# A change to a kernel

A Trainium2 kernel in raw Bass. Each change is traced through the code before it is run; then its result is given, and at the end why.

## The inputs

From the reference program:

~~~python
kernel_name = 'mk_prb_d1_jaxref_r8_cf0fcd'
_drawn_inputs = setup_inputs
def setup_inputs(seed: int=0):
    np.random.seed(seed)
    _w = jnp.asarray
    def _L0_attn_setup():
        import jax, jax.numpy as jnp
        import numpy as np
        N_HEAD = 16
        NEG_INF = jnp.finfo(jnp.float32).min
        key = jax.random.key(seed)
        k1, k2, k3, k4 = jax.random.split(key, 4)
        B, T, C = (4, 256, 128)
        x = jax.random.normal(k1, (B, T, C), dtype=jnp.float32)
        w_attn = jax.random.normal(k2, (C, 3 * C), dtype=jnp.float32) * C ** (-0.5)
        w_proj = jax.random.normal(k3, (C, C), dtype=jnp.float32) * C ** (-0.5)
        decay_raw = jax.random.normal(k4, (N_HEAD,), dtype=jnp.float32)
        return {'x': x, 'w_attn': w_attn, 'w_proj': w_proj, 'decay_raw': decay_raw}
    _L0_attn_in = _L0_attn_setup()
    def _L0_ffn_setup():
        import jax, jax.numpy as jnp
        import numpy as np
        B, T, D = (2, 256, 128)
        E, DFF, TOPK = (8, 512, 2)
        TEMPERATURE = 1.0
        key = jax.random.key(seed)
        k_x, k_w1, k_w2, k_r = jax.random.split(key, 4)
        x = jax.random.normal(k_x, (B, T, D), dtype=jnp.float32)
        W1 = jax.random.normal(k_w1, (E, DFF, D), dtype=jnp.float32) * 0.02
        W2 = jax.random.normal(k_w2, (E, D, DFF), dtype=jnp.float32) * 0.02
        Wr = jax.random.normal(k_r, (E, D), dtype=jnp.float32) * 0.02
        return {'x': x, 'W1': W1, 'W2': W2, 'Wr': Wr}
    _L0_ffn_in = _L0_ffn_setup()
    _d = {'L0_attn_x': _L0_attn_in['x'], 'L0_attn_w_attn': _L0_attn_in['w_attn'], 'L0_attn_w_proj': _L0_attn_in['w_proj'], 'L0_attn_decay_raw': _L0_attn_in['decay_raw'], 'L0_ffn_W1': _L0_ffn_in['W1'], 'L0_ffn_W2': _L0_ffn_in['W2'], 'L0_ffn_Wr': _L0_ffn_in['Wr']}
    _x0 = _d['L0_attn_x']
    _d['L0_attn_x'] = jax.random.normal(jax.random.fold_in(jax.random.key(seed), 1), (8, 512, 128), dtype=_x0.dtype)
    del _x0
    return _d
def setup_inputs(seed=0):
    import zlib
    import numpy as np
    out = dict(_drawn_inputs(seed))
    spreads = {}
    factors = {}
    for name, (base, spread) in spreads.items():
        noise = np.random.default_rng([zlib.crc32(name.encode()), seed]).standard_normal(out[name].shape)
        drawn = base * np.exp(spread * noise) if base else spread * noise
        out[name] = jnp.asarray(drawn.astype(out[name].dtype))
    for name, factor in factors.items():
        out[name] = (out[name] * factor).astype(out[name].dtype)
    return out
~~~

## The kernel

This version passes the check below. Parts that the changes do not touch are left out, as marked.

~~~python
from contextlib import ExitStack
import concourse.bass as bass
from concourse import mybir
F32 = mybir.dt.float32
F32R = mybir.dt.float32r
I32 = mybir.dt.int32
U32 = mybir.dt.uint32
BF16 = mybir.dt.bfloat16
ALU = mybir.AluOpType
ACT = mybir.ActivationFunctionType
AX = mybir.AxisListType
P = 128
BATCH, SEQ, C = 8, 512, 128
HEADS = 16
HD = C // HEADS
QUADS = 4
QROWS = P // QUADS
GROUPS = HEADS // QUADS
NGROUP = BATCH * GROUPS
TILES = SEQ // P
NTILE = BATCH * TILES
EXPERTS, DFF = 8, 512
FT = DFF // P
EPS = 1e-5
SCALE = float(HD) ** -0.5
NEG = -3.0e38
KINDS = 6
HEAD_ROWS = KINDS * HD
STRIP = 2 * QROWS
UNITS = 10
P1_TILES = (((0, 3),), ((0, 2), (384, 0)), ((0, 1), (256, 1)), ((0, 3),), ((0, 2), (384, 0)))
DVE_BATCHES, POOL_BATCHES = (0, 1, 3, 4, 6, 7), (2, 5)
ROUTE = {2: {0: ("R1",), 1: ("R2",), 3: ("R3",)},
         3: {0: ("R4",), 1: ("R5",), 3: ("R6",)},
         4: {0: ("R7", "GX"), 1: ("CT",), 3: ("R8",)},
         5: {0: ("R9",), 3: ("R10",)},
         6: {0: ("R11",), 3: ("R12",)},
         7: {0: ("R13",), 3: ("R14",)},
         8: {0: ("R15",)},
         11: {0: ("R16",)},
         12: {0: ("R17",)}}
FIRST_SEND_SLOT = 8
ALL_UNITS = UNITS * NGROUP
TOPK = 2
EARLY = {0: (("VL", 12), ("LN", 4), ("LN", 5)),
         1: (("NX", 16), ("VS", 12), ("LC", 4), ("LN", 6), ("LN", 7), ("CZ", 1)),
         2: (("XB", 16), ("XS", 16), ("NX", 20), ("LC", 8), ("LN", 8), ("LN", 9)),
         3: (("VL", 16), ("XB", 20), ("XS", 20), ("VS", 16), ("NX", 24), ("LC", 12), ("LN", 10), ("LN", 11), ("CZ", 2)),
         4: (("VL", 20), ("XB", 24), ("XS", 24), ("VS", 20), ("NX", 28), ("LC", 16), ("LN", 12), ("LN", 13))}
EARLY_1 = (("VL", 24), ("XB", 28), ("XS", 28), ("VS", 24), ("LC", 20), ("LN", 14), ("LN", 15), ("CZ", 3), ("VL", 28),
           ("VS", 28), ("LC", 24), ("LC", 28))
SENDS = 3
SECOND_PICK_SLOT = FIRST_SEND_SLOT + -(-NTILE // SENDS)
SLOTS = (BATCH * SEQ * TOPK + EXPERTS * (P - 1)) // P
RING = 8
ROWS_LAG = 2
ROW = C + 2
TOKEN_ROW = 1 + ROW
NOWHERE = 1 << 20
WIDE = C + EXPERTS
POOL_NORMS = (1, 2, 3)
NORM_PARTS = (slice(0, TILES), slice(TILES, 4 * TILES), slice(4 * TILES, NTILE))
VCOL = HD + 1
VROW = HEADS * VCOL + QROWS - VCOL + 1
ACT_UNITS = 2
FILLS = 8
PICKS_STEP, GAP_STEP = 12, 13
TWO23 = 8388608.0
LAST_SLOT = NGROUP + 5
def score_place(tile, quad):
    pair, strip = quad // 2, quad % 2
    i = {3: 3 * pair, 2: 3 * pair + 1, 0: 3 * pair + 1, 1: 2}[tile]
    return 2 * i + strip, {3: 0, 2: 0, 0: 384, 1: pair * 256}[tile]
def probs_place(tile, quad):
    pair, strip = quad // 2, quad % 2
    if tile == 2:
        return 5 * pair + 4, strip * 256
    return 5 * pair + strip + (0 if tile == 0 else 2), 384 if tile == 3 else 0
def slot_steps(n):
    steps = []
    def step(kind, index, limit, *more):
        if 0 <= index < limit:
            steps.append((kind, index - n, *more))
    def per_batch(kind, phase):
        if (n - phase) % GROUPS == 0:
            b = (n - phase) // GROUPS
            if 0 <= b < BATCH and b >= {"XT": 2, "V": 1}.get(kind, 0 if kind in ("YT", "PJ") else 1):
                steps.append((kind, b * GROUPS - n))
    def route(i):
        for kind in ROUTE.get(n, {}).get(i, ()):
            steps.append((kind, 0))
    def p1(i):
        step("P1", n, NGROUP, i)
        route(i)
        if n == 0:
            steps.extend(EARLY.get(i, ()))
        if n == 1 and i == 0:
            steps.extend((kind, c - n) for kind, c in EARLY_1)
    if n == NGROUP + 1:
        steps.append(("MI", 0))
    step("KD", n + 1, NGROUP)
    step("QD", n + 1, NGROUP)
    p1(0)
    step("TE", n - 1, NGROUP, 0, 2)
    per_batch("KA", -3)
    per_batch("QA", -2)
    per_batch("VR", -2)
    per_batch("V", -1)
    per_batch("YT", 8)
    step("SA", n, NGROUP)
    step("PV", n - 2, NGROUP, 0)
    p1(1)
    per_batch("KR", -3)
    per_batch("QR", -2)
    step("TE", n - 1, NGROUP, 2, 4)
    step("PV", n - 2, NGROUP, 1)
    per_batch("KM", -3)
    per_batch("QM", -2)
    if n == NGROUP + 4:
        steps += [("MD", 0, 1), ("MU", 0, 2)]
    per_batch("PJ", 8)
    if n == NGROUP + 4:
        for s in range(2, SLOTS):
            steps.append(("MD", 0, s))
            if s + 2 < SLOTS:
                steps.append(("MU", 0, s + 1))
    if n == SECOND_PICK_SLOT:
        steps.append(("SR", 0))
    pick = int(n > SECOND_PICK_SLOT)
    first = SENDS * (n - (SECOND_PICK_SLOT + 1 if pick else FIRST_SEND_SLOT))
    if 0 <= first < NTILE:
        steps.append(("SC", 0, pick, first, min(NTILE, first + SENDS)))
    if n < FILLS:
        steps.append(("FL", 0, n))
    p1(2)
    step("TE", n - 1, NGROUP, 4, 6)
    step("PV", n - 2, NGROUP, 2)
    per_batch("KL", -3)
    per_batch("QL", -2)
    p1(3)
    step("TE", n - 1, NGROUP, 6, 8)
    step("PV", n - 2, NGROUP, 3)
    per_batch("KW", -3)
    per_batch("QW", -2)
    per_batch("XT", -4)
    p1(4)
    step("TE", n - 1, NGROUP, 8, 10)
    if n == NGROUP + 2:
        steps.append(("MU", 0, 0))
    step("NT", n - 3, NGROUP)
    if n == NGROUP + 2:
        steps += [("MD", 0, 0), ("MU", 0, 1)]
    if n in (NGROUP - 2, NGROUP - 1, NGROUP):
        steps.append(("WL", 0, n - (NGROUP - 2)))
    return steps
PROLOGUE = [
    ("BN", 0, 0, 0, 4), ("RS", 0, 0), ("NX", 0), ("WU", 18), ("XB", 0), ("KA", 0), ("QA", 0), ("WU", 16),
    ("BN", 0, 1, 4, 16), ("RS", 0, 1), ("NP", 4), ("NP", 8), ("NP", 12),
    ("KR", 0), ("QR", 0), ("KM", 0), ("QM", 0), ("LN", 0), ("LN", 1),
    ("KL", 0), ("QL", 0), ("KW", 0, 0), ("QW", 0, 0), ("KD", 0), ("QD", 0), ("KW", 0, 1), ("QW", 0, 1),
    ("VL", 0), ("XB", 4), ("LN", 2), ("LN", 3), ("CZ", 0),
    ("BN", 0, 2, 16, 20), ("BN", 0, 2, 20, 24), ("VL", 4), ("XB", 8), ("XS", 8),
    ("BN", 0, 2, 24, 28), ("VL", 8), ("XB", 12), ("XS", 12), ("BN", 0, 2, 28, 32), ("RS", 0, 2),
    ("V0", 0), ("VS", 4), ("VS", 8), ("LC", 0)]
MISC_KINDS = ("KA", "QA", "VL", "NT", "YT", "PJ", "CT")
def misc_uses():
    uses = {}
    for kind, d, *_ in PROLOGUE:
        if kind in MISC_KINDS:
            uses[kind, d] = len(uses)
    for n in range(LAST_SLOT):
        for kind, d, *_ in slot_steps(n):
            if kind in MISC_KINDS:
                uses[kind, n + d] = len(uses)
    return uses
MISC = misc_uses()
class At:
    def __init__(self, c):
        self.c = c
    def groups(self, per, more=0):
        return per * self.c + more
    def batches(self, per, more=0):
        return per * (self.c // GROUPS) + more
    def misc(self, kind, more=0):
        return MISC[kind, self.c] + more
    def misc_before(self, kind, groups, more=0):
        return MISC[kind, self.c - groups] + more
    @property
    def g(self):
        return self.c % GROUPS
    def ring(self, size):
        return self.c % size
    @property
    def parity(self):
        return self.c // GROUPS % 2
def run_prologue(steps):
    for kind, d, *more in PROLOGUE:
        if kind in steps:
            steps[kind](At(d), *more)
def run_slots(steps):
    for n in range(LAST_SLOT):
        for kind, d, *more in slot_steps(n):
            if kind in steps:
                steps[kind](At(n + d), *more)
def build(nc, x_in, w_attn, w_proj, decay_raw, w1t, w2t, wrt, out):
    with ExitStack() as ctx:
        def sb(name, shape, dt=F32):
            return ctx.enter_context(nc.sbuf_tensor(name, shape, dt))
        def sem(name):
            return ctx.enter_context(nc.semaphore(name))
        xt_dram = nc.dram_tensor("xt_dram", (BATCH - 2, P, SEQ), F32).ap()
        v_dram = nc.dram_tensor("v_dram", (BATCH - 1, P, TILES * WIDE), F32).ap()
        rows_dram = nc.dram_tensor("rows_dram", (SLOTS * P, ROW), F32).ap()
        k_dram, q_dram = (nc.dram_tensor(name, (2, HEADS * HEAD_ROWS, SEQ), BF16).ap() for name in ("k_dram", "q_dram"))
        picked_dram = nc.dram_tensor("picked_dram", (BATCH * SEQ * TOPK, C), F32).ap()
        ps1 = ctx.enter_context(nc.psum_tensor("ps1", [P, 4, 512], F32))
        psT = ctx.enter_context(nc.psum_tensor("psT", [P, 2, 512], F32))
        psO = ctx.enter_context(nc.psum_tensor("psO", [P, 512], F32))
        psM = ctx.enter_context(nc.psum_tensor("psM", [P, 512], F32))
        ident = sb("ident", [P, P])
        minus_half = sb("minus_half", [P, NTILE])
        w_qkv = sb("w_qkv", [P, 3 * C + EXPERTS])
        w_q = sb("w_q", [P, C])
        wo = sb("wo", [P, C])
        decay = sb("decay", [P, HEADS])
        decay_in = sb("decay_in", [P, HEADS])
        dec_neg = sb("dec_neg", [P, HEADS])
        dec_abs = sb("dec_abs", [P, HEADS])
        dec_exp = sb("dec_exp", [P, HEADS])
        dec_log = sb("dec_log", [P, HEADS])
        wdist = sb("wdist", [P, HEADS, SEQ])
        w2 = wdist[:, HEADS // 2:, :].rearrange("p h s -> p (h s)")
        slot_w1 = [wdist[:, j, :] for j in range(RING)]
        assert RING <= HEADS // 2
        x_all = sb("x_all", [P, NTILE, C])
        xn_all = sb("xn_all", [P, NTILE, TOKEN_ROW])
        mean = sb("mean", [P, NTILE])
        between = sb("between", [P, NTILE])
        var_eps = sb("var_eps", [P, NTILE])
        rstd = sb("rstd", [P, NTILE])
        xt = sb("xt", [P, 2, SEQ])
        values = sb("values", [P, 2, TILES, VROW])
        value_cols = values[:, :, :, 0:HEADS * VCOL].rearrange("p a t (h d) -> p a t h d", d=VCOL)
        v_back = sb("v_back", [P, TILES, WIDE])
        y = sb("y", [P, 2, TILES, C])
        yt = sb("yt", [P, SEQ])
        k_parts, q_parts = (sb(name, [P, 3, SEQ], BF16) for name in ("k_parts", "q_parts"))
        k_rows, q_rows = (sb(name, [P, 4, 2, SEQ], BF16) for name in ("k_rows", "q_rows"))
        row_max = sb("row_max", [P, 2, TILES, QUADS])
        scores = sb("scores", [P, 2, UNITS, SEQ])
        probs = sb("probs", [P, 2, UNITS, SEQ])
        early_part = probs[:, 1].rearrange("p u k -> p (u k)")
        dist, log_dist = early_part[:, 0:SEQ], early_part[:, SEQ:2 * SEQ]
        xt_early = early_part[:, 2 * SEQ:BATCH * SEQ].rearrange("p (b s) -> p b s", s=SEQ)
        stats = early_part[:, BATCH * SEQ:BATCH * SEQ + NTILE * 6].rearrange("p (t k) -> p t k", k=6)
        ones, before = (sb(name, [P, P], BF16) for name in ("ones", "before"))
        logits = sb("logits", [P, NTILE * EXPERTS])
        masked, pick1, pick2, places_f = (
            sb(name, [P, NTILE, EXPERTS]) for name in ("masked", "pick1", "pick2", "places_f"))
        picks = sb("picks", [P, NTILE, EXPERTS], BF16)
        counts = sb("counts", [P, NTILE + 1, EXPERTS])
        picked = probs[:].rearrange("p a u k -> p (a u k)")[:, 0:NTILE * TOPK * C].rearrange(
            "p (t k c) -> p t k c", k=TOPK, c=C)
        hidden_t = scores[:, 0, 0:2, :]
        slot_xt = scores[:, 0, 2, 0:2 * P].rearrange("p (r c) -> p r c", c=P)
        slot_y = [scores[:, 0, 3 + j // TILES, j % TILES * C:(j % TILES + 1) * C] for j in range(RING)]
        row_ring = sb("row_ring", [P, RING, ROW])
        slot_rows = [row_ring[:, j, :] for j in range(RING)]
        row_words = row_ring[:].rearrange("p r k -> p (r k)")
        past = row_words[:, 0:SLOTS * EXPERTS].rearrange("p (s e) -> p s e", e=EXPERTS)
        first_free = SLOTS * EXPERTS
        slot_no, slot_expert = (row_words[:, first_free + k * SLOTS:first_free + (k + 1) * SLOTS] for k in range(2))
        first_free += 2 * SLOTS
        top1, top2, best, gap_exp, place = (row_words[:, first_free + k * NTILE:first_free + (k + 1) * NTILE]
                                            for k in range(5))
        first_free += 5 * NTILE
        empty_row = row_words[:, first_free:first_free + ROW]
        assert first_free + ROW <= RING * ROW
        o_rows = sb("o_rows", [P, 2, SEQ])
        rden = sb("rden", [P, TILES, QUADS])
        rank = sb("rank", [P, EXPERTS])
        gate1 = sb("gate1", [P, NTILE])
        gate2 = sb("gate2", [P, NTILE])
        n_slots = sb("n_slots", [P, EXPERTS])
        ends_a = sb("ends_a", [P, EXPERTS])
        ends_b = sb("ends_b", [P, EXPERTS])
        places = sb("places", [P, TOPK, NTILE], I32)
        row_ids = sb("row_ids", [P, TOPK, NTILE], I32)
        expert_at = sb("expert_at", [P, SLOTS], I32)
        consts_dma = sem("consts_dma")
        first_x_loaded = sem("first_x_loaded")
        x_loaded = [sem(f"x_loaded{n}") for n in range(2)]
        decay_loaded = sem("decay_loaded")
        xt_full = sem("xt_full")
        xt_copied = sem("xt_copied")
        vo_free = sem("vo_free")
        v_stored = [sem(f"v_stored{k}") for k in range(3)]
        v_loaded = sem("v_loaded")
        values_ready = sem("values_ready")
        k_first = sem("k_first")
        q_first = sem("q_first")
        logits_ready = sem("logits_ready")
        w_loaded = sem("w_loaded")
        less_act = sem("less_act")
        pool_consts = sem("pool_consts")
        w_q_ready = sem("w_q_ready")
        decay_ready = sem("decay_ready")
        wdist_ready = sem("wdist_ready")
        wdist_causal = sem("wdist_causal")
        stats_ready = sem("stats_ready")
        var_ready = sem("var_ready")
        rstd_ready = sem("rstd_ready")
        xn_ready = sem("xn_ready")
        xn_pool = sem("xn_pool")
        misc_full = sem("misc_full")
        misc_free = sem("misc_free")
        hi_ready = sem("hi_ready")
        rest_ready = sem("rest_ready")
        mid_ready = sem("mid_ready")
        k_written = sem("k_written")
        q_written = sem("q_written")
        k_loaded = [sem(f"k_loaded{g}") for g in range(GROUPS)]
        q_loaded = [sem(f"q_loaded{g}") for g in range(GROUPS)]
        p1_full = sem("p1_full")
        p1_free = sem("p1_free")
        less_max = sem("less_max")
        turned = sem("turned")
        exp_ready = sem("exp_ready")
        pv_full = sem("pv_full")
        o_ready = sem("o_ready")
        den_ready = sem("den_ready")
        xt_stored = sem("xt_stored")
# ... lines 333 to 339 left out
        rows_sent = sem("rows_sent")
# ... lines 341 to 357 left out
        def xt_start(b):
            return xt[:, b, :] if b < 2 else xt_early[:, b - 2, :]
        def v_stage(b):
            flat = (probs[:, 0].rearrange("p u k -> p (u k)")[:, b * TILES * WIDE:(b + 1) * TILES * WIDE] if b < 6 else
                    o_rows[:].rearrange("p r k -> p (r k)")[:, 0:TILES * WIDE] if b == 6 else
                    y[:].rearrange("p r t c -> p (r t c)")[:, 0:TILES * WIDE])
            return flat.rearrange("p (t k) -> p t k", k=WIDE)
        def wait_staged(eng, b):
            eng.wait_ge(vo_free, b + 1)
            eng.wait_ge(misc_free, MISC["VL", b * GROUPS] + 1)
        def wait_v_stored(eng, last):
            eng.wait_ge(v_stored[0], 16 * 5)
            if last:
                eng.wait_ge(v_stored[1], 16)
                eng.wait_ge(v_stored[2], 16)
        def xt_bank(b):
            return psM[:] if b == 0 else psT[:, b % 2]
        def parts_bank(kind, at):
            return ps1[:, 2] if kind == "QA" and at.c == 0 else psM[:]
        half, w2_rows = EXPERTS * DFF // 2, w2t.rearrange("e (f p) c -> p (e f) c", p=P)
        w2_parts = (
            (w2[:, :half].rearrange("p (f c) -> p f c", c=C), w2_rows[:, :EXPERTS * FT // 2]),
            (w2[:, half:].rearrange("p (f c) -> p f c", c=C), w2_rows[:, EXPERTS * FT // 2:]))
        def add_picked(engine, eng, batches, summed):
            for n, b in enumerate(batches):
                x = x_all[:, b * TILES:(b + 1) * TILES, :]
                eng.wait_ge(picked_loaded[b], 16)
                for k in range(TOPK):
                    engine.tensor_tensor(x, x, picked[:, b * TILES:(b + 1) * TILES, k, :], ALU.add
                                         ).then_inc(summed, 1)
                    eng.wait_ge(summed, TOPK * n + k + 1)
        def part_rows(dst, at, some):
            return dst[at.parity].rearrange("(r k) s -> r k s", k=KINDS)[some]
        def head_rows(at, first):
            if at.c > 0:
                return slice(0, P)
            return slice(0, QROWS) if first == 0 else slice(QROWS, P)
        with nc.Block() as block:
            @block.sync
            def _(sp):
                def x_rows(b):
                    return x_in[b].rearrange("(t p) c -> p t c", p=P)
# ... lines 400 to 402 left out
                sp.dma_start(w_qkv[:, 0:3 * C], w_attn).then_inc(w_loaded, 16)
                for n, (first, end) in enumerate(((1, 4), (4, BATCH))):
                    sp.dma_start(x_all[:, first * TILES:end * TILES, :],
                                 x_in[first:end].rearrange("b (t p) c -> p (b t) c", p=P)).then_inc(x_loaded[n], 16)
                    if n == 0:
                        sp.dma_start(w_qkv[:, 3 * C:], wrt).then_inc(consts_dma, 16)
                sp.dma_start(wo[:], w_proj).then_inc(consts_dma, 16)
                def fill_step(at, n):
                    if n == 0:
                        sp.wait_ge(slot_table, 2)
                    first, end = n * SLOTS // FILLS, (n + 1) * SLOTS // FILLS
                    sp.dma_start(rows_dram[first * P:end * P].rearrange("(s p) c -> p s c", p=P),
                                 empty_row.rearrange("p (s c) -> p s c", s=1).broadcast_to([P, end - first, ROW])
                                 ).then_inc(filled, 16)
                def xt_store(at):
                    b = at.c // GROUPS
                    sp.wait_ge(xt_copied, b + 1)
                    sp.dma_start(xt_dram[b - 2], xt_early[:, b - 2, :]).then_inc(xt_stored, 16)
                def values_store(at):
                    b = at.c // GROUPS
                    wait_staged(sp, b)
                    sp.dma_start(v_dram[b - 1], v_stage(b).rearrange("p t k -> p (t k)")
                                 ).then_inc(v_stored[max(0, b - 5)], 16)
                def values_load(at):
                    if at.c == GROUPS:
                        wait_v_stored(sp, True)
                    else:
                        sp.wait_ge(values_ready, at.batches(1))
                    sp.dma_start(v_back[:].rearrange("p t k -> p (t k)"),
                                 v_dram[bass.ds(at.batches(1, -1), 1)].rearrange("b p s -> p (b s)")
                                 ).then_inc(v_loaded, 16)
                def keys_write(at, part=1):
                    sp.wait_ge(misc_free, at.misc("KA", 1))
                    some = head_rows(at, part)
                    rows = part_rows(k_dram, at, some)
                    for first, n in ((0, 3), (3, 2), (5, 1)):
                        sp.dma_start(rows[:, first:first + n], k_parts[some, 0:n]
                                     ).then_inc(k_written if part else k_first, 16)
                def queries_write(at, part=1):
                    sp.wait_ge(misc_free, at.misc("QA", 1))
                    some = head_rows(at, part)
                    rows = part_rows(q_dram, at, some)
                    for part_no, (first, n) in enumerate(((0, 3), (3, 2), (5, 1))):
                        sp.dma_start(rows[:, first:first + n],
                                     q_parts[some, part_no:part_no + 1].broadcast_to([some.stop - some.start, n, SEQ])
                                     ).then_inc(q_written if part else q_first, 16)
                def rows_load(dst, src, at, loaded):
                    heads = src[at.parity].rearrange("(g a b r) s -> g b r a s", g=GROUPS, a=2, b=2)
                    for strip in range(2):
                        sp.dma_start(dst[strip * STRIP:strip * STRIP + HEAD_ROWS, at.ring(4)], heads[at.g, strip]
                                     ).then_inc(loaded[at.g], 16)
                def keys_load(at):
                    if at.c >= 4:
                        sp.wait_ge(p1_full, at.groups(UNITS, -3 * UNITS))
                    if at.c == 0:
                        sp.wait_ge(k_first, 48)
                    elif at.g == 0 or at.c == 1:
                        sp.wait_ge(k_written, at.batches(48, 48))
                    rows_load(k_rows, k_dram, at, k_loaded)
                def queries_load(at):
                    if at.c == 0:
                        sp.wait_ge(q_first, 48)
                    elif at.g == 0 or at.c == 1:
                        sp.wait_ge(q_written, at.batches(48, 48))
                    rows_load(q_rows, q_dram, at, q_loaded)
                def xt_step(at):
                    sp.wait_ge(xt_stored, 16 * (BATCH - 2))
                    sp.wait_ge(misc_free, at.misc_before("QA", GROUPS, 1))
                    sp.dma_start(xt[:, at.parity, :],
                                 xt_dram[bass.ds(at.batches(1, -2), 1)].rearrange("b p s -> p (b s)")
                                 ).then_inc(xt_loaded, 16)
# ... lines 474 to 476 left out
                def load_w1(s):
                    start = sp.value_load(expert_at[0:1, bass.ds(s, 1)], min_val=0, max_val=(EXPERTS - 1) * DFF)
                    sp.dma_start(slot_w1[s % RING], w1t[:, bass.ds(start, DFF)]).then_inc(w1_loaded[s % RING], 16)
                def load_rows(s):
                    sp.dma_start(slot_rows[s % RING], rows_dram[s * P:(s + 1) * P, :]
                                 ).then_inc(rows_loaded[s % RING], 16)
                def expert_loads(at, part):
                    sp.wait_ge(p1_free, ALL_UNITS - (2 - part) * UNITS)
                    if part == 0:
                        sp.wait_ge(slot_table, 6)
                        for s in range(RING):
                            load_w1(s)
                    else:
                        sp.dma_start(*w2_parts[part - 1]).then_inc(w2_dma, 16)
                def first_rows(at):
                    sp.wait_ge(rows_sent, 16 * TOPK * NTILE)
                    for s in range(RING):
                        load_rows(s)
                def next_loads(at, s):
                    if s + RING < SLOTS:
                        sp.wait_ge(up_full, s + 1)
                        load_w1(s + RING)
                    done = s - ROWS_LAG
                    if done >= 0 and done + RING < SLOTS:
                        sp.wait_ge(y_sent[done % RING], 16 * (done // RING + 1))
                        load_rows(done + RING)
# ... lines 503 to 509 left out
                for b in range(BATCH):
                    if b in DVE_BATCHES:
                        sp.wait_ge(dve_summed, TOPK * (DVE_BATCHES.index(b) + 1))
                    else:
                        sp.wait_ge(pool_summed, TOPK * (POOL_BATCHES.index(b) + 1))
                    sp.dma_start(out[b].rearrange("(t p) c -> p t c", p=P),
# ... lines 516 to 519 left out
            def _(pool):
# ... lines 521 to 541 left out
                def rstd_step(at, n):
                    tiles = NORM_PARTS[n]
                    pool.wait_ge(var_ready, 3 * n + 3)
                    nc.gpsimd.tensor_tensor(rstd[:, tiles], var_eps[:, tiles], minus_half[:, tiles], ALU.pow
                                            ).then_inc(rstd_ready, 1)
                def normalise_step(at):
                    b = at.c // GROUPS
                    pool.wait_ge(rstd_ready, 2)
                    for t in range(b * TILES, (b + 1) * TILES):
                        last = nc.gpsimd.tensor_scalar(xn_all[:, t, 3:], x_all[:, t, :], mean[:, t:t + 1],
                                                       rstd[:, t:t + 1], ALU.subtract, ALU.mult)
                    last.then_inc(xn_pool, 1)
                def logits_step(at):
                    b = at.c // GROUPS
                    wait_staged(pool, b)
                    nc.gpsimd.tensor_copy(logits[:].rearrange("p (t e) -> p t e", e=EXPERTS)[:, b * TILES:(b + 1) * TILES, :],
                                          v_stage(b)[:, :, C:]).then_inc(logits_ready, 1)
                def causal_step(at):
                    g = at.c
                    pool.wait_ge(wdist_ready, (g + 1) * QUADS)
                    w = wdist[:, g * QUADS:(g + 1) * QUADS, SEQ - P:]
                    nc.gpsimd.affine_select(out=w, in_=w, compare_op=ALU.is_ge, fill=-NEG, base=0,
                                            pattern=[[0, QUADS], [-1, P]], channel_multiplier=1
                                            ).then_inc(wdist_causal, 1)
                run_prologue({"RS": rstd_step, "NP": normalise_step, "CZ": causal_step, "LC": logits_step})
                def less_step(at, i):
# ... lines 568 to 570 left out
                    for strip in range(2):
                        u = 2 * i + strip
                        pool.wait_ge(p1_free, at.groups(UNITS, u + 1))
                        for k, (col, tile) in enumerate(P1_TILES[i]):
                            quad = 2 * (k if i == 2 else i // 3) + strip
                            part = scores[:, r, u, col:col + (tile + 1) * P]
                            last = nc.gpsimd.tensor_scalar(part, part, -1.0, row_max[:, r, tile, quad:quad + 1],
                                                           ALU.mult, ALU.add)
                        last.then_inc(less_max, 1)
                def send_step(at, pick, first, end):
                    if first == 0:
                        if pick == 0:
                            pool.wait_ge(filled, 16 * FILLS)
                        pool.wait_ge(rows_ready, pick + 1)
                    for t in range(first, end):
                        nc.gpsimd.indirect_dma_start(
                            out=rows_dram, out_offset=bass.IndirectOffsetOnAxis(ap=xn_all[:, t, 0:1].bitcast(U32), axis=0),
                            in_=xn_all[:, t, 1:], in_offset=None).then_inc(rows_sent, 16)
                def slot_send(at, s):
                    pool.wait_ge(y_ready, s + 1)
                    nc.gpsimd.nop(nofuse=True)
                    nc.gpsimd.indirect_dma_start(
                        out=picked_dram, out_offset=bass.IndirectOffsetOnAxis(
                            ap=slot_rows[s % RING][:, 0:1].bitcast(U32), axis=0),
                        in_=slot_y[s % RING], in_offset=None, bounds_check=last_row, oob_is_err=False
                    ).then_inc(y_sent[s % RING], 16)
                last_row = nc.gpsimd.to_reg(BATCH * SEQ * TOPK - 1)
                run_slots({"CZ": causal_step, "LC": logits_step, "P1": less_step, "SC": send_step, "MD": slot_send})
                add_picked(nc.gpsimd, pool, POOL_BATCHES, pool_summed)
            @block.scalar
            def _(act):
# ... lines 602 to 607 left out
                def ln_step(at):
                    h = at.c
                    if h == 0:
                        act.wait_ge(act_init, 3)
                        act.wait_ge(decay_ready, 1)
                    nc.scalar.activation(wdist[:, h, :], log_dist, ACT.Ln, bias=1.0, scale=decay[:, h:h + 1]
                                         ).then_inc(wdist_ready, 1)
                def xt_copy(at):
                    b = at.c // GROUPS
                    act.wait_ge(xt_full, b + 1)
                    nc.scalar.activation(xt_start(b), xt_bank(b), ACT.Copy).then_inc(xt_copied, 1)
                def wide_copy(at):
                    act.wait_ge(misc_full, at.misc("VL", 1))
                    nc.scalar.activation(v_stage(at.c // GROUPS)[:, 0:2, :],
                                         psO[:, 0:2 * WIDE].rearrange("p (t k) -> p t k", k=WIDE), ACT.Copy
                                         ).then_inc(vo_free, 1)
                def first_values(at):
                    wait_staged(act, 0)
                    nc.scalar.activation(value_cols[:, 0, :, :, 0:HD],
                                         v_stage(0)[:, :, 0:C].rearrange("p t (h d) -> p t h d", d=HD), ACT.Copy
                                         ).then_inc(values_ready, 1)
                def gap_step(at):
                    act.wait_ge(gates_step, GAP_STEP)
                    nc.scalar.activation(gap_exp, gap_exp, ACT.Exp).then_inc(gap_ready, 1)
                def counts_copy(at):
                    act.wait_ge(misc_full, at.misc("CT", 1))
                    nc.scalar.activation(counts[:].rearrange("p t e -> p (t e)"), psM[:, 0:(NTILE + 1) * EXPERTS], ACT.Copy
                                         ).then_inc(misc_free, 1)
                def less_act_step(at):
                    r = at.ring(2)
                    for u in range(ACT_UNITS):
                        act.wait_ge(p1_free, at.groups(UNITS, u + 1))
                        part = scores[:, r, u, :]
                        nc.scalar.activation(part, part, ACT.Identity, scale=-1.0, bias=row_max[:, r, TILES - 1, u:u + 1]
                                             ).then_inc(less_act, 1)
                def hi_step(kind, parts, written, first_written):
                    def step(at):
                        act.wait_ge(misc_full, at.misc(kind, 1))
                        if at.c > 0:
                            act.wait_ge(written, at.batches(48))
                        if at.c == GROUPS:
                            act.wait_ge(first_written, 48)
                        nc.scalar.activation(parts[:, 0], parts_bank(kind, at), ACT.Copy).then_inc(hi_ready, 1)
                    return step
                def mid_step(kind, number, parts):
                    def step(at):
                        act.wait_ge(rest_ready, at.batches(2, number))
                        nc.scalar.activation(parts[:, 1], parts_bank(kind, at), ACT.Copy).then_inc(mid_ready, 1)
                    return step
                def v_step(at):
                    act.wait_ge(v_loaded, at.batches(16))
                    act.wait_ge(pv_full, at.groups(1, -GROUPS))
                    nc.scalar.activation(value_cols[:, at.parity, :, :, 0:HD],
                                         v_back[:, :, 0:C].rearrange("p t (h d) -> p t h d", d=HD),
                                         ACT.Copy).then_inc(values_ready, 1)
                def exp_step(at, w0, w1):
                    if w0 == 0 and at.c >= 2:
                        act.wait_ge(pv_full, at.groups(1, -1))
                    if w0 == 0 and at.c == 0:
                        wait_v_stored(act, False)
                        act.wait_ge(logits_ready, 6)
                    if w0 == 0 and at.c == 1:
                        act.wait_ge(xt_stored, 16 * (BATCH - 2))
                    for w in range(w0, w1):
                        act.wait_ge(turned, at.groups(UNITS, w + 1))
                        nc.scalar.activation(probs[:, at.ring(2), w, :], psT[:, w % 2], ACT.Exp, scale=-1.0
                                             ).then_inc(exp_ready, 1)
                def pv_step(at, chunk):
                    if chunk == 3:
                        act.wait_ge(pv_full, at.groups(1, 1))
                        if at.c == 0:
                            wait_v_stored(act, True)
                            act.wait_ge(logits_ready, BATCH)
                        nc.scalar.activation(o_rows[:, at.ring(2), :], psO[:], ACT.Copy).then_inc(o_ready, 1)
                def yt_step(at):
                    act.wait_ge(misc_full, at.misc("YT", 1))
                    nc.scalar.activation(yt[:], psM[:], ACT.Copy).then_inc(misc_free, 1)
                def hidden_step(at, s):
                    s += 1
                    act.wait_ge(up_full, s + 1)
                    if s >= 2:
                        act.wait_ge(down_full, s - 1)
                    nc.scalar.activation(hidden_t[:, s % 2], ps1[:, s % 2], ACT.Silu).then_inc(hidden_ready, 1)
# ... lines 691 to 698 left out
            def _(dve):
# ... lines 700 to 709 left out
                def norm_sums(n):
# ... lines 711 to 722 left out
                    v.scalar_tensor_tensor(out=var, in0=gap, scalar=0.25, in1=var, op0=ALU.mult, op1=ALU.add
                                           ).then_inc(var_ready, 1)
                def norm_stats(at, n, first, end):
                    if first == NORM_PARTS[n].start:
                        dve.wait_ge((first_x_loaded, *x_loaded)[n], 16)
                    for t in range(first, end):
                        last = v.bn_stats(stats[:, t, :], x_all[:, t, :])
                    if end < NORM_PARTS[n].stop:
                        return
                    last.then_inc(stats_ready, 1)
# ... lines 733 to 739 left out
                def normalise(at):
                    b = at.c // GROUPS
                    dve.wait_ge(rstd_ready, 1 if b == 0 else 3)
                    for t in range(b * TILES, (b + 1) * TILES):
                        last = v.tensor_scalar(xn_all[:, t, 3:], x_all[:, t, :], mean[:, t:t + 1],
                                               rstd[:, t:t + 1], ALU.subtract, ALU.mult)
                    last.then_inc(xn_ready, 1)
                def rest_step(kind, number, parts):
                    def step(at):
                        dve.wait_ge(hi_ready, at.batches(2, number))
                        bank = parts_bank(kind, at)
                        nc.vector.tensor_tensor(bank, bank, parts[:, 0], ALU.subtract).then_inc(rest_ready, 1)
                    return step
                def lo_step(kind, number, parts):
                    def step(at):
                        dve.wait_ge(mid_ready, at.batches(2, number))
                        nc.vector.tensor_tensor(parts[:, 2], parts_bank(kind, at), parts[:, 1], ALU.subtract
                                                ).then_inc(misc_free, 1)
                    return step
                def wide_copy(at):
                    dve.wait_ge(misc_full, at.misc("VL", 1))
                    v.tensor_copy(v_stage(at.c // GROUPS)[:, 2:4, :],
                                  psM[:, 0:2 * WIDE].rearrange("p (t k) -> p t k", k=WIDE)).then_inc(misc_free, 1)
# ... lines 763 to 767 left out
                def step(instruction):
                    done[0] += 1
                    instruction.then_inc(gates_step, 1)
                    dve.wait_ge(gates_step, done[0])
                lg = logits[:].rearrange("p (t e) -> p t e", e=EXPERTS)
                def wide(t):
                    return t.rearrange("p (t a) -> p t a", a=1).broadcast_to([P, NTILE, EXPERTS])
                ranks = rank[:].rearrange("p (a e) -> p a e", a=1).broadcast_to([P, NTILE, EXPERTS])
                def best_of(src, top, pick):
                    step(v.tensor_reduce(top, src, AX.X, ALU.max))
                    step(v.tensor_tensor(pick[:], src, wide(top), ALU.is_equal))
                def best_rank(pick):
                    step(v.tensor_tensor(pick[:], pick[:], ranks, ALU.mult))
                    step(v.tensor_reduce(best, pick[:], AX.X, ALU.max))
                def first_best(pick):
                    step(v.tensor_tensor(pick[:], pick[:], wide(best), ALU.is_equal))
                def route_best1(at):
                    dve.wait_ge(logits_ready, BATCH)
                    dve.wait_ge(ident_ready, 4)
                    best_of(lg, top1, pick1)
                def route_rank1(at):
                    best_rank(pick1)
                def route_pick1(at):
                    first_best(pick1)
                    step(v.scalar_tensor_tensor(out=masked[:], in0=pick1[:], scalar=NEG, in1=lg,
                                                op0=ALU.mult, op1=ALU.add))
                def route_best2(at):
                    best_of(masked[:], top2, pick2)
                def route_rank2(at):
                    best_rank(pick2)
                def route_pick2(at):
                    first_best(pick2)
                    step(v.tensor_tensor(picks[:], pick1[:], pick2[:], ALU.add))
                    assert done[0] == PICKS_STEP
                def route_gap(at):
                    step(v.tensor_tensor(gap_exp, top2, top1, ALU.subtract))
                    assert done[0] == GAP_STEP
                def route_gates(at):
                    dve.wait_ge(gap_ready, 1)
                    step(v.tensor_scalar(gate1[:], gap_exp, 1.0, None, ALU.add))
                    step(v.reciprocal(gate1[:], gate1[:]))
                    step(v.tensor_tensor(gate2[:], gate1[:], gap_exp, ALU.mult))
                def running_sum(a, b, d):
                    v.tensor_copy(b[:, 0:d], a[:, 0:d])
                    step(v.tensor_tensor(b[:, d:], a[:, d:], a[:, 0:EXPERTS - d], ALU.add))
                def route_slots(at):
                    dve.wait_ge(misc_free, MISC["CT", 4] + 1)
                    step(v.tensor_scalar(n_slots[:], counts[:, NTILE, :], 1.0 / P,
                                         (P - 1.0) / P - (P - 1.0) / (2 * P), ALU.mult, ALU.add))
                    step(v.tensor_scalar(n_slots[:], n_slots[:], TWO23, None, ALU.add))
                    step(v.tensor_scalar(n_slots[:], n_slots[:], TWO23, None, ALU.subtract))
                def route_ends(at):
                    running_sum(n_slots, ends_a, 1)
                    running_sum(ends_a, ends_b, 2)
                    running_sum(ends_b, ends_a, 4)
                def route_starts(at):
                    step(v.tensor_tensor(ends_b[:], ends_a[:], n_slots[:], ALU.subtract))
                    step(v.tensor_scalar(ends_b[:], ends_b[:], float(P), None, ALU.mult))
                def route_places(at):
                    step(v.tensor_tensor(places_f[:], counts[:, 0:NTILE, :],
                                         ends_b[:].rearrange("p (a e) -> p a e", a=1).broadcast_to([P, NTILE, EXPERTS]),
                                         ALU.add))
                def place_of(k, pick):
                    step(v.tensor_tensor(pick[:], pick[:], places_f[:], ALU.mult))
                    step(v.tensor_reduce(place, pick[:], AX.X, ALU.add))
                    step(v.tensor_copy(places[:, k, :], place))
                def route_place1(at):
                    place_of(0, pick1)
                def route_place2(at):
                    place_of(1, pick2)
                def set_rows(k, gate):
                    v.tensor_copy(xn_all[:, :, 0].bitcast(I32), places[:, k, :])
                    v.tensor_copy(xn_all[:, :, 1].bitcast(I32), row_ids[:, k, :])
                    v.tensor_copy(xn_all[:, :, 2], gate[:]).then_inc(rows_ready, 1)
                def route_first(at):
                    dve.wait_ge(slot_table, 5)
                    set_rows(0, gate1)
                def spread(t, axis, n):
                    return t.rearrange("p (a b) -> p a b", **{axis: 1}).broadcast_to([P, SLOTS, EXPERTS])
                def route_past(at):
                    step(v.tensor_tensor(past, spread(slot_no, "b", SLOTS), spread(ends_a[:], "a", EXPERTS), ALU.is_ge))
                    step(v.tensor_reduce(slot_expert, past, AX.X, ALU.add))
                def route_experts(at):
                    step(v.tensor_scalar(slot_expert, slot_expert, EXPERTS - 1.0, float(DFF), ALU.min, ALU.mult))
                    v.tensor_copy(expert_at[:], slot_expert).then_inc(slot_table, 1)
                def p1_step(at, i):
# ... lines 854 to 859 left out
                    for strip in range(2):
# ... lines 861 to 863 left out
                        for k, (col, tile) in enumerate(P1_TILES[i]):
                            quad = 2 * (k if i == 2 else i // 3) + strip
                            n = (tile + 1) * P
                            last = nc.vector.tensor_tensor_reduce(
# ... lines 868 to 871 left out
                def send_second(at):
                    dve.wait_ge(rows_sent, 16 * NTILE)
                    set_rows(1, gate2)
# ... lines 875 to 887 left out
                def pj_step(at):
                    dve.wait_ge(misc_full, at.misc("PJ", 1))
                    x = x_all[:, bass.ds(at.batches(TILES), TILES), :]
                    nc.vector.tensor_tensor(x, psM[:].rearrange("p (t c) -> p t c", t=TILES), x,
                                            ALU.add).then_inc(misc_free, 1)
                def token_copy(s):
                    dve.wait_ge(slot_xt_full, s + 1)
                    v.tensor_copy(slot_xt[:, s % 2], ps1[:, 2 + s % 2, 0:P]).then_inc(slot_xt_ready, 1)
                def first_tokens(at):
                    token_copy(0)
                    token_copy(1)
                def next_tokens(at, s):
                    if s + 2 < SLOTS:
                        token_copy(s + 2)
                def slot_out(at, s):
                    dve.wait_ge(down_full, s + 1)
                    v.tensor_scalar(slot_y[s % RING], psT[:, s % 2, 0:C], slot_rows[s % RING][:, 1:2], None,
                                    ALU.mult).then_inc(y_ready, 1)
# ... lines 906 to 914 left out
            def _(pe):
                pe.wait_ge(ident_ready, 4)
                mm = nc.tensor.matmul
                def misc_use(at, kind):
                    if MISC[kind, at.c]:
                        pe.wait_ge(misc_free, at.misc(kind))
                def transposes(src):
                    for t in range(TILES):
                        last = nc.tensor.transpose(psM[:, t * P:(t + 1) * P], src(t), ident[:])
                    last.then_inc(misc_full, 1)
                def warm_up(at):
                    for _ in range(at.c):
                        mm(ps1[:, 3, 0:P], ident[:], ident[:], start=True, stop=True)
                def xt_turn(at):
                    b = at.c // GROUPS
                    if b in POOL_NORMS:
                        pe.wait_ge(xn_pool, b)
                    else:
                        pe.wait_ge(xn_ready, 1 if b == 0 else b - 2)
                    if b >= 3:
                        pe.wait_ge(xt_copied, b - 1)
                    for t in range(TILES):
                        last = nc.tensor.transpose(xt_bank(b)[:, t * P:(t + 1) * P], xn_all[:, b * TILES + t, 3:], ident[:])
                    last.then_inc(xt_full, 1)
                def wide_step(at):
# ... lines 940 to 942 left out
                    if b == 0:
                        pe.wait_ge(consts_dma, 32)
                    else:
                        pe.wait_ge(vo_free, b)
                    for t in range(TILES):
                        bank = psO if t < 2 else psM
                        last = mm(bank[:, t % 2 * WIDE:(t % 2 + 1) * WIDE], xt_start(b)[:, t * P:(t + 1) * P],
                                  w_qkv[:, 2 * C:], start=True, stop=True)
                    last.then_inc(misc_full, 1)
                def counts_step(at):
                    misc_use(at, "CT")
                    pe.wait_ge(gates_step, PICKS_STEP)
                    mm(psM[:, 0:NTILE * EXPERTS], before[:], picks[:].rearrange("p t e -> p (t e)"), start=True, stop=False)
                    mm(psM[:, NTILE * EXPERTS:(NTILE + 1) * EXPERTS], ones[:], picks[:, NTILE - 1, :], start=False, stop=False)
                    for t in range(NTILE - 1):
                        last = mm(psM[:, (t + 1) * EXPERTS:(NTILE + 1) * EXPERTS], ones[:],
                                  picks[:, t:t + 1, :].broadcast_to([P, NTILE - t, EXPERTS]),
                                  start=False, stop=t == NTILE - 2)
                    last.then_inc(misc_full, 1)
                def all_heads_step(kind, w):
                    def step(at):
                        if at.c > 0:
                            misc_use(at, kind)
                        elif kind == "KA":
                            pe.wait_ge(xt_copied, 1)
                        if kind == "KA" and (at.c >= 2 * GROUPS):
                            pe.wait_ge(xt_loaded, at.batches(16, -16))
                        if at.c == 0:
                            pe.wait_ge(w_q_ready, 2)
                        mm(parts_bank(kind, at), w, xt[:, at.parity, :], start=True, stop=True).then_inc(misc_full, 1)
                    return step
                def p1_step(at, i):
# ... lines 975 to 980 left out
                    for k, (col, tile) in enumerate(P1_TILES[i]):
                        pair = k if i == 2 else i // 3
                        n = (tile + 1) * P
                        for strip in range(2):
# ... lines 985 to 991 left out
                def turn_step(at, w0, w1):
                    for w in range(w0, w1):
                        pair, v = w // 5, w % 5
                        pe.wait_ge(less_max, at.groups(UNITS - ACT_UNITS, 4 if pair == 0 else 8))
                        pe.wait_ge(less_act, at.groups(ACT_UNITS, ACT_UNITS))
                        if at.c == 0 and w == 0:
                            pe.wait_ge(xt_copied, BATCH)
                        if at.c * UNITS + w >= 2:
# ... lines 1000 to 1002 left out
                        elif v < 4:
                            blocks = [(t, 1, 2 * pair + v - 2) for t in range(1, 4)] + [(3, 3, 2 * pair + v - 2)]
                        else:
                            blocks = [(t, 2, 2 * pair + strip) for strip in range(2) for t in range(2, 4)]
                        for place, (t, key, quad) in enumerate(blocks):
# ... lines 1008 to 1012 left out
                def pv_step(at, chunk):
                    if chunk == 0 and at.c == 0:
                        pe.wait_ge(vo_free, BATCH)
                    if chunk == 0 and at.c > 0:
                        pe.wait_ge(o_ready, at.groups(1))
                    if chunk == 0 and at.g == 0:
                        pe.wait_ge(values_ready, at.batches(1, 1))
                    tile = (0, 1, 3, 2)[chunk]
# ... lines 1021 to 1028 left out
                def nt_step(at):
                    misc_use(at, "NT")
                    pe.wait_ge(o_ready, at.groups(1, 1))
                    transposes(lambda t: o_rows[:, at.ring(2), t * P:(t + 1) * P])
                def yt_step(at):
                    misc_use(at, "YT")
                    transposes(lambda t: y[:, at.parity, t, :])
                def pj_step(at):
                    misc_use(at, "PJ")
                    for t in range(TILES):
                        last = mm(psM[:, t * C:(t + 1) * C], yt[:, t * P:(t + 1) * P], wo[:], start=True, stop=True)
                    last.then_inc(misc_full, 1)
                def turn_tokens(s):
                    pe.wait_ge(rows_loaded[s % RING], 16 * (s // RING + 1))
                    if s >= 2:
                        pe.wait_ge(slot_xt_ready, s - 1)
                    nc.tensor.transpose(ps1[:, 2 + s % 2, 0:P], slot_rows[s % RING][:, 2:], ident[:]
                                        ).then_inc(slot_xt_full, 1)
                def up(s):
                    pe.wait_ge(slot_xt_ready, s + 1)
                    pe.wait_ge(w1_loaded[s % RING], 16 * (s // RING + 1))
                    if s >= 2:
                        pe.wait_ge(hidden_ready, s - 1)
                    for f in range(FT):
                        last = mm(ps1[:, s % 2, f * P:(f + 1) * P], slot_w1[s % RING][:, f * P:(f + 1) * P],
                                  slot_xt[:, s % 2], start=True, stop=True)
                    last.then_inc(up_full, 1)
                def first_slots(at):
                    pe.wait_ge(slot_table, 6)
                    pe.wait_ge(p1_free, ALL_UNITS)
                    turn_tokens(0)
                    turn_tokens(1)
                    up(0)
                def next_slot(at, s):
                    up(s + 1)
                    if s + 2 < SLOTS:
                        turn_tokens(s + 2)
# ... lines 1066 to 1085 left out
def kernel(L0_attn_x, L0_attn_w_attn, L0_attn_w_proj, L0_attn_decay_raw, L0_ffn_W1, L0_ffn_W2, L0_ffn_Wr):
# ... lines 1087 to 1100 left out
    args = [nc.dram_tensor(k, v.shape, mybir.dt.from_np(v.dtype), kind="ExternalInput").ap() for k, v in arrays.items()]
    out = nc.dram_tensor("out", (BATCH, SEQ, C), F32, kind="ExternalOutput").ap()
# ... lines 1103 to 1105 left out
~~~

## The check

Each version is built for the chip and then run in the instruction-level simulator with its race detector on. The run must end, and the outputs must be finite and agree with the reference within bounds. A version can fail by a data race, a semaphore race, a deadlock, NaN or inf, wrong values, a read of memory that it has not written, or a refusal by the build. The simulator fills memory that was never written with NaN and refuses most reads of bytes that still belong to an earlier tile.

## Change 1, to the kernel above

~~~diff
--- before.py
+++ after.py
@@ -49,8 +49,8 @@
          4: (("VL", 20), ("XB", 24), ("XS", 24), ("VS", 20), ("NX", 28), ("LC", 16), ("LN", 12), ("LN", 13))}
 EARLY_1 = (("VL", 24), ("XB", 28), ("XS", 28), ("VS", 24), ("LC", 20), ("LN", 14), ("LN", 15), ("CZ", 3), ("VL", 28),
            ("VS", 28), ("LC", 24), ("LC", 28))
-SENDS = 3
-SECOND_PICK_SLOT = FIRST_SEND_SLOT + -(-NTILE // SENDS)
+SENDS = 5
+SECOND_PICK_SLOT = FIRST_SEND_SLOT + -(-2 * NTILE // SENDS)
 SLOTS = (BATCH * SEQ * TOPK + EXPERTS * (P - 1)) // P
 RING = 8
 ROWS_LAG = 2
@@ -127,9 +127,12 @@
     if n == SECOND_PICK_SLOT:
         steps.append(("SR", 0))
     pick = int(n > SECOND_PICK_SLOT)
-    first = SENDS * (n - (SECOND_PICK_SLOT + 1 if pick else FIRST_SEND_SLOT))
-    if 0 <= first < NTILE:
-        steps.append(("SC", 0, pick, first, min(NTILE, first + SENDS)))
+    k = n - (SECOND_PICK_SLOT + 1 if pick else FIRST_SEND_SLOT)
+    first, end = SENDS * k // 2, min(NTILE, SENDS * (k + 1) // 2)
+    if n == NGROUP:
+        end = NTILE
+    if n <= NGROUP and 0 <= first < end:
+        steps.append(("SC", 0, pick, first, end))
     if n < FILLS:
         steps.append(("FL", 0, n))
     p1(2)
~~~

### Trace

1. The diff by hunk.
 - Hunk 1: `SENDS` goes from 3 to 5, and `SECOND_PICK_SLOT` becomes `FIRST_SEND_SLOT + -(-2 * NTILE // SENDS)`. This moves the slot of step `SR`, which touches `xn_all` columns 0 to 2, `rows_ready` and the wait on `rows_sent`.
 - Hunk 2: the tile range of each `SC` step is now `SENDS * k // 2` to `min(NTILE, SENDS * (k + 1) // 2)`. At `n == NGROUP` the end is forced to `NTILE`, and nothing is issued after that slot. This touches the indirect DMAs from `xn_all` to `rows_dram`, and `rows_sent`.
 - No buffer, PSUM bank, shape or semaphore is added.

2. Constants. `NTILE` = 8 * 4 = 32 and `NGROUP` = 8 * 4 = 32. `-2 * NTILE // SENDS` is -64 // 5 = -13, so `SECOND_PICK_SLOT` is 8 + 13 = 21. In the old code, -32 // 3 = -11 gave slot 19.

3. First-pick ranges, with k = n - 8.
 - n=8: 0 to 2. n=9: 2 to 5. n=10: 5 to 7. n=11: 7 to 10.
 - n=12: 10 to 12. n=13: 12 to 15. n=14: 15 to 17. n=15: 17 to 20.
 - n=16: 20 to 22. n=17: 22 to 25. n=18: 25 to 27. n=19: 27 to 30.
 - n=20: k=12, first 30, end min(32, 32) = 32.
 Each end equals the next first by the same formula, so no tile is skipped or sent twice. For n=7, k is -1 and first is -5 // 2 = -3, which `0 <= first` rejects. At n=21, `pick` is still 0 because the test is `n > SECOND_PICK_SLOT`; k=13 gives first 32 and end min(32, 35) = 32, so `first < end` is false. There are exactly 32 first sends.

4. Second-pick ranges, with k = n - 22. n=22 gives 0 to 2 and n=23 gives 2 to 5; n=27 (k=5) gives 12 to 15; n=31 (k=9) gives 22 to 25. At n=32, k=10 gives first 25 and a natural end of 27, which `if n == NGROUP: end = NTILE` lifts to 32. Suspicion: are tiles 27 to 31 lost through the `n <= NGROUP` cut? No: slot 32 sends 25 to 31, seven tiles. `LAST_SLOT` is 37, so slot 32 is walked by `run_slots`. The total is 32 again.

5. Semaphore counts. Each send does `.then_inc(rows_sent, 16)`, so the first pick yields 512 and both picks 1024. `send_second` waits for `16 * NTILE` = 512, and `first_rows` waits for `16 * TOPK * NTILE` = 1024. Could a second-pick increment satisfy the 512 wait early? The second pick's first trip has `first == 0` at n=22 and waits `rows_ready, pick + 1` = 2. The second increment of `rows_ready` comes from `set_rows(1, gate2)`, behind the 512 wait. Only the 32 first sends can therefore supply the 512. The Trainium skill's DMA page says that only the full increment of 16 per DMA means its data has landed; 512 is the sum of all full increments, so no partial mixture reaches it. The same holds for 1024.

6. `xn_all` overwrite. `set_rows` writes columns 0 to 2 of every tile, while the sends read column 0 as offsets and `xn_all[:, t, 1:]` as data. The second write waits for all 32 DMAs to complete. The second sends all follow the `rows_ready` wait at n=22 in the pool's order. Later trips, including the seven-tile trip, have no wait of their own but lie behind that one. `rows_ready` is incremented on the last of three DVE copies, whose queue the skill calls strict FIFO. `set_rows` itself is unaltered, and nothing printed writes these columns between slot 22 and the end.

7. First send readiness. `FIRST_SEND_SLOT` stays 8 and `ROUTE[8]` still holds `R15` at `p1(0)`. The first trip still has first 0, so the `filled` wait at `16 * FILLS` = 128 and the `rows_ready` wait at 1 both run. `FL` runs in slots 0 to 7 on sync, earlier than any use. The table binding `R15` to a function is in the left-out part; it is unaltered.

8. Deadlock around `SR`. DVE in slot 21 blocks until the sends of slot 20 finish. In slot 20 the pool issues `SC` after `less_step` for i = 0 and 1, which need `p1_free` of units 0 to 3 of group 20. DVE computes all of group 20 before it enters slot 21. The head of `less_step` is left out (lines 568 to 570), so any wait in it would not be visible. The distance is one slot, as 18 to 19 was before, but the batch phase differs: at n=21, (21 + 3) % 4 = 0, so `KA`, `KR`, `KM` and `KL` share the slot. `KR` precedes `SR` on DVE and waits for `hi_ready` from ACT, fed by PE's `KA`. PE places `KA` after `TE` part 0 of group 20, which needs `less_max`. Here `turn_step` asks for 4 more units of `less_max`, produced by the pool in slot 20, some after the sends. Do those pool steps need DVE beyond `SR`? They wait for `p1_free` of group 20, already given. The sends issue without waiting on DVE for anything later than `rows_ready` 1. `KL` follows `SR` on DVE and delays `misc_free`, but the pool's slot-20 sends do not use it. No cycle appears.

9. The late end. Previously the last send lay in slot 30; now it is in slot 32. In slots 30 and 31 the pool still interleaves `less_step` with two or three sends. In slot 32 `step("P1", n, NGROUP, i)` adds nothing, so the seven sends come without a `less_step` behind them. The next pool work is `MD` in slot 34. `MI` is at n=33 and heads that slot, so sync reaches `first_rows` after issuing `WL` part 2. The pool never waits on `first_rows` before finishing the sends, so 1024 is reached. After `MI`, sync has only slot loads, the `picked` loads and stores: the last `XT` is at n=24 and `KD`/`QD` end at n=30.

10. Buffers reused at the boundary. `load_rows` overwrites `row_ring`, whose aliases `past`, `slot_no`, `top1`, `place` and `empty_row` are last used by the route steps up to slot 12 and the fills. `SR` reads `gate2`, `places` and `row_ids`, each with its own `sb` buffer, so moving it from 19 to 21 touches no alias. `rows_dram` is read only behind the 1024 wait, so the later sends are ordered before it. `wdist`, taken over by `WL`, is not read by the sends.

11. `slot_steps` also feeds `misc_uses`. `SC` and `SR` are not in `MISC_KINDS`, so `MISC` numbering is unchanged. In the printed code `SENDS` is used only in the two altered places.

12. Weighing. Coverage is exact, both thresholds are met by exactly the intended increments, and the new `SR` slot closes no cycle. The riskiest access is the seven-tile send of slot 32 against `load_rows` reading `rows_dram`; `sp.wait_ge(rows_sent, 16 * TOPK * NTILE)` closes it. What remains open is the left-out head of `less_step`, which the change does not alter. The forecast is a pass.

Verdict before the run: it passes the check (chance of passing: 94 in 100).

### Result

The version passed the check.

## Why change 1 passed

A near version failed with a data race:

~~~text
RaceCondition: Single-core race (core 0)
WRITE(rows_dram) without proper synchronization with prior op WRITE(rows_dram) that updates rows_sent to 960, but this WRITE only waited on rows_sent >= 512. Both are SDMA packets (numbered per (queue, engine) ring, over the whole run, in the order their producers registered them): prior is packet #59 on SWDGE queue 0 (qPoolDynamic) engine 0; current is packet #64 on SWDGE queue 0 (qPoolDynamic) engine 0: same ring (engine 0), but no packet from #59 up to (not including) #64 carries DMB or WB, and a bit on the later packet itself orders nothing before it. Remedy: DMB or WB on the earlier packe [cut]
[cut]
~~~

From that version to this one:

~~~diff
--- before.py
+++ after.py
@@ -132,5 +132,5 @@
     if n == NGROUP:
         end = NTILE
-    if 0 <= first < end:
+    if n <= NGROUP and 0 <= first < end:
         steps.append(("SC", 0, pick, first, end))
     if n < FILLS:
~~~

The easiest break is sending a tile twice. The ranges come from `SENDS * k // 2`, but slot 32 overrides the end: k=10 gives first 25 and a natural end of 27, raised to 32. The formula does not know this. At n=33, k=11 gives 27 to 30, and at n=34, k=12 gives 30 to 32. `if n <= NGROUP and 0 <= first < end:` cuts off both, so each pick sends each of the 32 tiles once.

The near version lacks `n <= NGROUP`. Its message fits exactly: `rows_sent` = 960 is the 60th send, 32 first-pick sends plus tiles 0 to 27 of the second pick, so tile 27. Packet #64, numbered from 0, is the 65th send, the first one of slot 33: tile 27 again, likely the same rows of `rows_dram`. The pool had only the 512 wait, inherited through `rows_ready`.

The rule comes from the message, and the Trainium skill's DMA page agrees: two DMAs on one engine and queue are not ordered in their writes; the page names a wait on the first one's completion semaphore as what orders them. The near version would also raise `rows_sent` to 69 * 16 = 1104, so `16 * TOPK * NTILE` = 1024 would no longer cover every write before `load_rows` (not run).

On a chip. No chip run of this version is shown, and a pass in the simulator leaves that open.

The trace in hindsight. The forecast was right. Steps 3 and 4 decided it: 32 sends per pick. Step 4 asked only whether the cut loses tiles 27 to 31. It did not run n=33 and n=34, where without the cut tiles 27 to 31 go out a second time; step 1's "nothing is issued after that slot" is the fact that mattered.

Step 8's "units 0 to 3" rests on the left-out head of `less_step`: `UNITS - ACT_UNITS` makes 8 pool units a group and `less_act_step` takes units 0 and 1, so the pool likely waits for units 2 and 3 there. Its conclusion stands. The pass settles, for the simulator, the doubts about a cycle around `SR` and the late sends of slot 32.

To carry over. When a chunked range is stretched at one slot to finish early, run the formula for the following slots too: without a cut they issue the tail again, and on one DMA ring the second write is not ordered behind the first.
